# A change to a kernel

A Trainium2 kernel in raw Bass. Each change is traced through the code before it is run; then its result is given, and at the end why.

## The inputs

The reference program's inputs, by name, type and shape:

~~~text
x: float32 [32, 32, 256]
itok_B_0_7: int32 [32]
fside_8xS_0: float32 [8, 32]
L0_cond_weights: float32 [8, 32, 32]
L0_attn_W_qkv: float32 [256, 768]
L0_attn_b_qkv: float32 [768]
L0_attn_W_out: float32 [256, 256]
L0_attn_b_out: float32 [256]
L0_cond2_Wg: float32 [256, 1024]
L0_cond2_Wu: float32 [256, 1024]
L0_cond2_Wd: float32 [1024, 256]
L0_cond2_Ag: float32 [8, 256, 16]
L0_cond2_Bg: float32 [8, 16, 1024]
L0_cond2_Au: float32 [8, 256, 16]
L0_cond2_Bu: float32 [8, 16, 1024]
L0_cond2_Ad: float32 [8, 1024, 16]
L0_cond2_Bd: float32 [8, 16, 256]
L0_ffn_W1: float32 [1024, 256]
L0_ffn_W2: float32 [256, 1024]
L0_ffn_W3: float32 [1024, 256]
~~~

## The kernel

This version passes the check below. Parts that the changes do not touch are left out, as marked.

~~~python
from contextlib import ExitStack
import numpy as np
import concourse.bass as bass
from concourse import mybir
F32 = mybir.dt.float32
F32R = mybir.dt.float32r
BF16 = mybir.dt.bfloat16
I32 = mybir.dt.int32
ALU = mybir.AluOpType
ACT = mybir.ActivationFunctionType
AX = mybir.AxisListType
P = 128
B, T, D = 32, 32, 256
TOK = B * T
HALVES = 2
NG = TOK // P
HT = TOK // HALVES
BH = B // HALVES
SLOTS = P // T
GROUPS = BH // SLOTS
DC = D // P
NH, DH = 16, 16
PAIRS = P // (2 * DH)
QUADS = PAIRS // 2
QR = P // QUADS
TILES_S = DC * QUADS
TILES_Y = DC * SLOTS // 2
N, R = 8, 16
H = 1024
HC = H // P
SCALE = 1.0 / DH
MASKED = -1e30
C_CAUSAL = 0
C_NROW = C_CAUSAL + T
C_NCOL = C_NROW + N
C_PCOL = C_NCOL + 1
C_PAR = C_PCOL + 1
C_FOUR = C_PAR + 2
C_ODD = C_FOUR + 4
C_SLOT = C_ODD + 2
C_COND = C_SLOT + SLOTS
C_FSIDE = C_COND + T * N
C_BIAS = C_FSIDE + T
C_END = C_BIAS + 4 * DC
B_Q, B_K, B_V, B_O = (C_BIAS + i * DC for i in range(4))
W_Q, W_K, W_V, W_OUT, W_A, W_GU = 0, 1, 2, 3, 4, 5
W_D0 = W_GU + HC
W_AD, W_D1, W_BD = W_D0 + 1, W_D0 + 2, W_D0 + 3
W_F = W_BD + 1
BATCHES = W_F + HC
COLS = ([DC * DC * P] * 5 + [(DC + 1) * 2 * P] * HC + [HC * P] * 3 + [DC * P] + [DC * 2 * P] * HC)
RING = 6144
STAGES = 3
STAGE_COLS = max(COLS)
STARTS = [sum(COLS[:i]) for i in range(BATCHES)]
def ring_places():
    places, live, at = [], [], 0
    for n, cols in enumerate(COLS):
        if at + cols > RING:
            at = 0
        need = max([m + 1 for m, lo, hi in live if lo < at + cols and at < hi], default=0)
        live = [(m, lo, hi) for m, lo, hi in live if m + 1 > need] + [(n, at, at + cols)]
        places.append((at, need))
        at += cols
    return places
PLACES = ring_places()
WARM_UP = 12
KEEP_WARM = (4, 2, 8, 4)
def psum_tiles():
    names = [("xc", s, c) for s in range(HALVES) for c in range(DC)]
    def qk(s):
        return [(name, s, m) for m in range(DC) for name in ("q", "k")]
    def v(s):
        return [("v", s, j) for j in range(GROUPS // 2)]
    def scores(s):
        return [("s", s, i) for i in range(TILES_S)]
    def values(s, c):
        return [("y", s, 2 * c + i) for i in range(2)]
    names += qk(0) + v(0) + scores(0) + qk(1) + v(1) + scores(1)
    names += values(0, 0) + values(0, 1) + values(1, 0) + values(1, 1) + [("fold", 0, j) for j in range(4)]
    names += [("o", s, m) for s in range(HALVES) for m in range(DC)]
    names += [("z", s, a) for s in range(HALVES) for a in range(2)]
    names += [(a, s, m) for m in range(HC) for a in ("gate", "up") for s in range(HALVES)]
    names += [(a, s, 0) for a in ("d0", "zd", "d1") for s in range(HALVES)]
    names += [(a, s, m) for m in range(HC) for a in ("f1", "f3") for s in range(HALVES)]
    names += [("w2", s, m) for m in range(DC) for s in range(HALVES)]
    return {name: (n % 8, n // 8) for n, name in enumerate(names)}
TILES = psum_tiles()
LAST_USE = ([("q", 1, 1), ("k", 1, 1), ("v", 1, 1), ("o", 1, 1), ("z", 1, 1)]
            + [("up", 1, m) for m in range(HC)] + [("zd", 1, 0)] * 2 + [("d1", 1, 0)] * 2
            + [("f3", 1, m) for m in range(HC)])
GATED = [(name, s, m) for name in ("up", "f3") for m in range(HC) for s in range(HALVES)]
PRODUCTS = ([("z", s, a) for s in range(HALVES) for a in range(2)] + GATED[:2 * HC]
            + [("zd", s, 0) for s in range(HALVES)] + GATED[2 * HC:])
def build(nc, index, first, x_slots, w_stream, matrices, w2_t, x_feat, out):
    with ExitStack() as ctx:
        def sb(name, shape, dt=F32):
            return ctx.enter_context(nc.sbuf_tensor(name, shape, dt))
        def sem(name):
            return ctx.enter_context(nc.semaphore(name))
        const = sb("const", [P, C_END])
        matrix = sb("matrix", [P, 2 * P])
        index_i = sb("index_i", [P, NG + B], I32)
        index_f = sb("index_f", [P, NG + B])
        had = sb("had", [P, P], F32R)
# ... lines 106 to 111 left out
        cond_sel = sb("cond_sel", [P, NG, T])
        warm = sb("warm", [P, HT], BF16)
        k_bias = sb("k_bias", [P, DC, 4])
        ident_bf = sb("ident_bf", [P, P], BF16)
# ... lines 116 to 118 left out
        row_inv = sb("row_inv", [P, HALVES, TILES_S, 16])
        resid = sb("resid", [P, DC, TOK])
        raw = sb("raw", [P, STAGES, STAGE_COLS])
        tmp_a = sb("tmp_a", [P, 4, HT])
        tmp_b = sb("tmp_b", [P, 4, HT])
        w_hi = sb("w_hi", [P, RING], F32R)
        w_lo = sb("w_lo", [P, RING], F32R)
        with ExitStack() as folding:
            w2_fold = folding.enter_context(nc.sbuf_tensor("w2_fold", [P, 2, HC * D], F32))
        w2_hi = sb("w2_hi", [P, HC, D], F32R)
        w2_lo = sb("w2_lo", [P, HC, D], F32R)
        act_hi = sb("act_hi", [P, DC, TOK], F32R)
        act_lo = sb("act_lo", [P, DC, TOK], F32R)
        aux_hi = sb("aux_hi", [P, DC, TOK], F32R)
        aux_lo = sb("aux_lo", [P, DC, TOK], F32R)
        with ExitStack() as early:
            def eb(name, shape, dt=F32):
                return early.enter_context(nc.sbuf_tensor(name, shape, dt))
# ... lines 137 to 140 left out
        h_hi = sb("h_hi", [P, HC, TOK], F32R)
        h_lo = sb("h_lo", [P, HC, TOK], F32R)
# ... lines 143 to 156 left out
        banks = [ctx.enter_context(nc.psum_tensor(f"bank{i}", [P, HT], F32)) for i in range(8)]
        index_loaded = sem("index_loaded")
        const_loaded = sem("const_loaded")
        matrix_loaded = sem("matrix_loaded")
# ... lines 161 to 165 left out
        w_lo_made = sem("w_lo_made")
        bank_full = [sem(f"bank_full{i}") for i in range(8)]
        bank_free = [sem(f"bank_free{i}") for i in range(8)]
        setup = sem("setup")
# ... lines 170 to 200 left out
        y_split = sem("y_split")
        x1_hi_made = sem("x1_hi_made")
        x1_split = sem("x1_split")
        prod_hi_made = sem("prod_hi_made")
        prod_split = sem("prod_split")
        y2_hi_made = sem("y2_hi_made")
        out_made = sem("out_made")
        out_stored = sem("out_stored")
        Z, GU, ZD, FF = 0, 4, 4 + 2 * HC, 6 + 2 * HC
        LAST = FF + 2 * HC
        def tile(name, s, m):
            return banks[TILES[name, s, m][0]]
        def wait_full(eng, name, s, m):
            bank, before = TILES[name, s, m]
            eng.wait_ge(bank_full[bank], before + 1)
        def full(ins, name, s, m):
            ins.then_inc(bank_full[TILES[name, s, m][0]], 1)
        def free(ins, name, s, m):
            ins.then_inc(bank_free[TILES[name, s, m][0]], 1)
        def wait_read(eng, name, s, m):
            bank, before = TILES[name, s, m]
            eng.wait_ge(bank_free[bank], before + 1)
        def half(s):
            return slice(s * HT, (s + 1) * HT)
        def y_cols(s, i):
            return q_t[:, i // 2, half(s)].rearrange("p (g j n) -> p j g n", g=GROUPS, j=SLOTS // 2)[:, i % 2]
        def y_part(s, i, h):
            return tile("y", s, i)[:, h * 2 * P:(h + 1) * 2 * P].rearrange("p (g n) -> p g n", g=GROUPS)
        def f32(ap):
            return ap.bitcast(F32)
        block = ctx.enter_context(nc.Block())
        @block.sync
        def _(sp):
            sp.dma_start(index_i[:, :], index).then_inc(index_loaded, 16)
            sp.dma_start(const[:, :], first).then_inc(const_loaded, 16)
            def load_weights(n):
                if n >= STAGES:
                    sp.wait_ge(w_lo_made, n - STAGES + 1)
                sp.dma_start(raw[:, n % STAGES, 0:COLS[n]], w_stream[:, STARTS[n]:STARTS[n] + COLS[n]])\
                  .then_inc(raw_loaded[n % STAGES], 16)
            for n in range(STAGES):
                load_weights(n)
            sp.dma_start(matrix[:, :], matrices).then_inc(matrix_loaded, 16)
            sp.dma_start(tmp_b[:, :, :], w2_t.rearrange("p (j n) -> p j n", j=4)).then_inc(w2_loaded, 16)
            sp.dma_start(resid[:, :, :], x_feat).then_inc(resid_loaded, 16)
            for n in range(STAGES, BATCHES):
                load_weights(n)
            for j in range(4):
                m, s = j // HALVES, j % HALVES
                sp.wait_ge(out_made, j + 1)
                sp.dma_start(out[m * P:(m + 1) * P, half(s)], tmp_b[:, (LAST + j) % 4, :])\
                  .then_inc(out_stored, 16)
            sp.wait_ge(out_stored, 4 * 16)
        @block.tensor
        def _(pe):
            def claim(name, s, m):
                bank, before = TILES[name, s, m]
                if before:
                    pe.wait_ge(bank_free[bank], before)
                return banks[bank]
            def weights(n):
                pe.wait_ge(w_lo_made, n + 1)
                at = PLACES[n][0]
                return w_hi[:, at:at + COLS[n]], w_lo[:, at:at + COLS[n]]
            def unit(w, u):
                return w[0][:, u * P:(u + 1) * P], w[1][:, u * P:(u + 1) * P]
            def both(tiles, w, xs, start, stop):
                last = []
                for ps, (x_hi, _) in zip(tiles, xs):
                    pe.matmul(ps[:, :], w[0], x_hi, start=start, stop=False)
                for ps, (_, x_lo) in zip(tiles, xs):
                    pe.matmul(ps[:, :], w[0], x_lo, start=False, stop=False)
                for ps, (x_hi, _) in zip(tiles, xs):
                    last.append(pe.matmul(ps[:, :], w[1], x_hi, start=False, stop=stop))
                return last
            def rows(hi, lo, c, ss=(0, 1)):
                return [(hi[:, c, half(s)], lo[:, c, half(s)]) for s in ss]
            pe.wait_ge(warm_made, 1)
            for _ in range(WARM_UP):
                pe.matmul(banks[7][:, :], warm[:, 0:P], warm[:, :], start=True, stop=True)
            for s in range(HALVES):
                for c in range(DC):
                    ps = claim("xc", s, c)
                    if c == 0:
                        pe.wait_ge(blk_made, s + 1)
                        pe.wait_ge(x_loaded[s], 16)
                    for g in range(GROUPS):
                        n = s * GROUPS + g
                        pe.matmul(ps[:, g * P:(g + 1) * P], x_slot[:, n, c * P:(c + 1) * P], cond_blk[:, n],
                                  start=(g == 0), stop=False, skip_group_check=True)
                    if s == 0 and c == 0:
                        pe.wait_ge(ones_made, 1)
                        pe.wait_ge(fbias_made, 2)
                    for fb in (fb_hi, fb_lo):
                        last = pe.matmul(ps[:, :], ones[:, :], fb[:, s * BH:(s + 1) * BH, :], start=False,
                                         stop=fb is fb_lo, skip_group_check=True)
                    full(last, "xc", s, c)
            def qk(s):
                for c in range(DC):
                    wait_read(pe, "xc", s, c)
                for m in range(DC):
                    for name, n in (("q", W_Q), ("k", W_K)):
                        w = weights(n)
                        ps = claim(name, s, m)
                        for c in range(DC):
                            last = both([ps], unit(w, m * DC + c), rows(act_hi, act_lo, c, [s]),
                                        c == 0, c == DC - 1)
                        full(last[0], name, s, m)
# ... lines 309 to 342 left out
            def fold():
                pe.wait_ge(had_made, 1)
                for j in range(4):
                    ps = claim("fold", 0, j)
                    pe.wait_ge(w2_raw_split, j + 1)
                    pe.matmul(ps[:, :], had[:, :], w2_hi[:, 2 * j:2 * j + 2, :], start=True, stop=False)
                    full(pe.matmul(ps[:, :], had[:, :], w2_lo[:, 2 * j:2 * j + 2, :], start=False, stop=True),
                         "fold", 0, j)
# ... lines 351 to 370 left out
            def project(s):
                w = weights(W_OUT)
                for m in range(DC):
                    ps = claim("o", s, m)
                    pe.wait_ge(y_split, DC * (s + 1))
                    for c in range(DC):
                        last = both([ps], unit(w, m * DC + c), rows(aux_hi, aux_lo, c, [s]), c == 0, c == DC - 1)
                    full(last[0], "o", s, m)
            def adapters_in(s):
                w = weights(W_A)
                for a in range(2):
                    ps = claim("z", s, a)
                    pe.wait_ge(x1_split, DC * (s + 1))
                    for c in range(DC):
                        last = both([ps], unit(w, a * DC + c), rows(act_hi, act_lo, c, [s]), c == 0, c == DC - 1)
                    full(last[0], "z", s, a)
            qk(0)
            v(0)
# ... lines 389 to 401 left out
            for m in range(HC):
                w = weights(W_GU + m)
                for a, name in enumerate(("gate", "up")):
                    tiles = [claim(name, s, m) for s in range(HALVES)]
                    for c in range(DC):
                        both(tiles, unit(w, a * (DC + 1) + c), rows(act_hi, act_lo, c), c == 0, False)
                    pe.wait_ge(z_split, 4)
                    last = both(tiles, unit(w, a * (DC + 1) + DC), rows(aux_hi, aux_lo, a), False, True)
                    for s in range(HALVES):
                        full(last[s], name, s, m)
            down = {}
            for name, n in (("d0", W_D0), ("zd", W_AD), ("d1", W_D1)):
                w = weights(n)
                tiles = down[name] = [claim(name, s, 0) for s in range(HALVES)]
                for k in range(HC):
                    pe.wait_ge(prod_split, GU - 4 + 2 * k + 2)
                    last = both(tiles, unit(w, k), rows(h_hi, h_lo, k), k == 0, name == "zd" and k == HC - 1)
                if name == "zd":
                    for s in range(HALVES):
                        full(last[s], name, s, 0)
            w = weights(W_BD)
            pe.wait_ge(prod_split, ZD - 4 + 2)
            for s in range(HALVES):
                for m, name in enumerate(("d0", "d1")):
                    last = both([down[name][s]], unit(w, m), rows(aux_hi, aux_lo, 0, [s]), False, True)
                    full(last[0], name, s, 0)
            for m in range(HC):
                w = weights(W_F + m)
                for a, name in enumerate(("f1", "f3")):
                    tiles = [claim(name, s, m) for s in range(HALVES)]
                    for ss in ([0], [1]) if m == 0 and a == 0 else ([0, 1],):
                        for s in ss:
                            wait_read(pe, "d0", s, 0)
                            wait_read(pe, "d1", s, 0)
                        for c in range(DC):
                            last = both([tiles[s] for s in ss], unit(w, a * DC + c),
                                        rows(act_hi, act_lo, c, ss), c == 0, c == DC - 1)
                        for s, ins in zip(ss, last):
                            full(ins, name, s, m)
            pe.wait_ge(w2_split, 4)
            for m in range(DC):
                tiles = [claim("w2", s, m) for s in range(HALVES)]
                if m == DC - 1:
                    steps = [[0], [1]]
                else:
                    steps = [[0, 1]]
                for ss in steps:
                    for k in range(HC):
                        pe.wait_ge(prod_split, FF - 4 + 2 * k + 2)
                        w = (w2_hi[:, k, m * P:(m + 1) * P], w2_lo[:, k, m * P:(m + 1) * P])
                        last = both([tiles[s] for s in ss], w, rows(h_hi, h_lo, k, ss), k == 0, k == HC - 1)
                    for s, ins in zip(ss, last):
                        full(ins, "w2", s, m)
        @block.scalar
        def _(act):
            for s in range(HALVES):
                act.dma_start(x_slot[:, s * GROUPS:(s + 1) * GROUPS, :],
                              x_slots[:, s * GROUPS:(s + 1) * GROUPS, :]).then_inc(x_loaded[s], 16)
            def split_weights(n):
                act.wait_ge(raw_loaded[n % STAGES], 16 * (n // STAGES + 1))
                at, need = PLACES[n]
                if need:
                    wait_full(act, *LAST_USE[need - 1])
                act.activation(w_hi[:, at:at + COLS[n]], raw[:, n % STAGES, 0:COLS[n]], ACT.Copy)\
                   .then_inc(w_hi_made, 1)
            split_weights(W_Q)
            split_weights(W_K)
            split_weights(W_V)
            for s in range(HALVES):
                for c in range(DC):
                    wait_full(act, "xc", s, c)
                    act.activation(act_hi[:, c, half(s)], tile("xc", s, c)[:, :], ACT.Copy)\
                       .then_inc(xc_hi_made, 1)
            def evacuate_qk(s):
                act.wait_ge(k_bias_made, 1)
                for m in range(DC):
                    wait_full(act, "q", s, m)
                    free(act.activation(q_t[:, m, half(s)], tile("q", s, m)[:, :], ACT.Identity,
                                        bias=const[:, B_Q + m:B_Q + m + 1]), "q", s, m)
                    wait_full(act, "k", s, m)
                    for e in range(2):
                        act.activation(k_x[:, s, m, :, e], tile("k", s, m)[:, :].rearrange(
                            "p (b t) -> p b t", t=T), ACT.Identity, scale=four[:, e:e + 1],
                            bias=k_bias[:, m, e:e + 1]).then_inc(keys_first, 1)
            def evacuate_v(s):
                for j in range(GROUPS // 2):
                    wait_full(act, "v", s, j)
                    g = s * GROUPS + 2 * j
                    free(act.activation(v_tok[:, g:g + 2, :], tile("v", s, j)[:, :].rearrange(
                        "p (g d) -> p g d", g=2), ACT.Copy), "v", s, j)
            def exps(s, *tiles):
                for i in tiles:
                    wait_read(act, "s", s, i)
                    act.activation(prob[:, s, i], prob[:, s, i], ACT.Exp, scale=SCALE).then_inc(exp_made, 1)
            def spread_slots(s, *tiles):
                for i in tiles:
                    n = TILES_S * s + i
                    act.wait_ge(turned, n + 1)
                    act.activation(prob_t[:, s, i, :, 1], prob_t[:, s, i, :, 0], ACT.Copy,
                                   scale=slot_of_pair[:, 1:2]).then_inc(spread, 1)
            for j in range(4):
                act.wait_ge(w2_loaded, 16)
                act.activation(w2_hi[:, 2 * j:2 * j + 2, :].rearrange("p k d -> p (k d)"), tmp_b[:, j, :],
                               ACT.Copy).then_inc(w2_raw_hi, 1)
            evacuate_qk(0)
            evacuate_v(0)
            split_weights(W_OUT)
            split_weights(W_A)
            exps(0, 0, 1, 2, 3)
            evacuate_qk(1)
            spread_slots(0, 0, 1)
            evacuate_v(1)
            spread_slots(0, 2, 3)
            exps(1, 0, 1, 2)
            def even_heads(s, *tiles):
                for i in tiles:
                    wait_full(act, "y", s, i)
                    act.activation(y_cols(s, i), y_part(s, i, 0), ACT.Copy, scale=parity[:, 0:1])\
                       .then_inc(y_even, 1)
            def attention_hi(s):
                for c in range(DC):
                    for i in range(2):
                        wait_read(act, "y", s, 2 * c + i)
                    act.activation(aux_hi[:, c, half(s)], q_t[:, c, half(s)], ACT.Identity,
                                   bias=const[:, B_V + c:B_V + c + 1]).then_inc(y_hi_made, 1)
            spread_slots(1, 0, 1)
            exps(1, 3)
            even_heads(0, 0, 1, 2, 3)
            spread_slots(1, 2, 3)
            attention_hi(0)
            even_heads(1, 0, 1, 2, 3)
            for j in range(4):
                wait_full(act, "fold", 0, j)
                free(act.activation(w2_fold[:, 0, 2 * j * D:(2 * j + 2) * D],
                                    tile("fold", 0, j)[:, :], ACT.Copy), "fold", 0, j)
            attention_hi(1)
            split_weights(W_GU)
            split_weights(W_GU + 1)
            for s in range(HALVES):
                for m in range(DC):
                    wait_read(act, "o", s, m)
                    act.activation(act_hi[:, m, half(s)], resid[:, m, half(s)], ACT.Copy)\
                       .then_inc(x1_hi_made, 1)
            def product_hi(n, dst):
                wait_read(act, *PRODUCTS[n])
                act.activation(dst, tmp_b[:, n % 4, :], ACT.Copy).then_inc(prod_hi_made, 1)
            def silu(n, name, s, m):
                if n >= 4:
                    wait_read(act, *GATED[n - 4])
                wait_full(act, name, s, m)
                free(act.activation(tmp_a[:, n % 4, :], tile(name, s, m)[:, :], ACT.Silu), name, s, m)
            for n in range(4):
                product_hi(Z + n, aux_hi[:, n % 2, half(n // 2)])
            split_weights(W_GU + 2)
            for m in range(HC):
                for s in range(HALVES):
                    silu(2 * m + s, "gate", s, m)
                split_weights(W_GU + m + 3)
                for s in range(HALVES):
                    product_hi(GU + 2 * m + s, h_hi[:, m, half(s)])
            act.wait_ge(butterfly, 6)
            for j in range(4):
                act.activation(w2_hi[:, 2 * j:2 * j + 2, :].rearrange("p k d -> p (k d)"),
                               w2_fold[:, 1, 2 * j * D:(2 * j + 2) * D], ACT.Copy)\
                   .then_inc(w2_hi_made, 1)
            for s in range(HALVES):
                product_hi(ZD + s, aux_hi[:, 0, half(s)])
            split_weights(W_GU + HC + 3)
            split_weights(W_F)
            for s in range(HALVES):
                for m, name in enumerate(("d0", "d1")):
                    wait_full(act, name, s, 0)
                    act.activation(act_hi[:, m, half(s)], tile(name, s, 0)[:, :], ACT.Copy)\
                       .then_inc(y2_hi_made, 1)
            for m in range(HC):
                if m + 1 < HC:
                    split_weights(W_F + m + 1)
                for s in range(HALVES):
                    silu(2 * HC + 2 * m + s, "f1", s, m)
                for s in range(HALVES):
                    product_hi(FF + 2 * m + s, h_hi[:, m, half(s)])
        @block.vector
        def _(dve):
            dve.memset(warm[:, :], 0.0).then_inc(warm_made, 1)
            dve.wait_ge(index_loaded, 16)
            dve.tensor_copy(index_f[:, :], index_i[:, :]).then_inc(setup, 1)
            dve.wait_ge(const_loaded, 16)
            dve.wait_ge(setup, 1)
            dve.tensor_tensor(onehot_slot[:, :, :], idx_slot.unsqueeze(2).to_broadcast([P, NG, N]),
                              const[:, C_NROW:C_NROW + N].unsqueeze(1).to_broadcast([P, NG, N]),
                              ALU.is_equal).then_inc(setup, 1)
            dve.tensor_scalar(onehot_n[:, :], idx_row, const[:, C_PCOL:C_PCOL + 1], None,
                              ALU.is_equal).then_inc(onehot_n_made, 1)
            for s in range(HALVES):
                g = slice(s * GROUPS, (s + 1) * GROUPS)
                dve.wait_ge(setup, 2)
                dve.tensor_tensor(cond_prod[:, g], cond_all.unsqueeze(1).to_broadcast([P, GROUPS, T, N]),
                                  onehot_slot[:, g, :].unsqueeze(2).to_broadcast([P, GROUPS, T, N]),
                                  ALU.mult).then_inc(prod_cond, 1)
                dve.wait_ge(prod_cond, s + 1)
                dve.tensor_reduce(cond_sel[:, g], cond_prod[:, g], AX.X, ALU.add).then_inc(sel_made, 1)
                dve.wait_ge(sel_made, s + 1)
                dve.tensor_tensor(cond_blk[:, g], cond_sel[:, g].unsqueeze(2)
                                  .to_broadcast([P, GROUPS, SLOTS, T]),
                                  const[:, C_SLOT:C_SLOT + SLOTS].unsqueeze(1).unsqueeze(3)
                                  .to_broadcast([P, GROUPS, SLOTS, T]), ALU.mult).then_inc(blk_made, 1)
            dve.tensor_scalar(adapter_mask[:, :], idx_row, const[:, C_NCOL:C_NCOL + 1], None,
                              ALU.is_equal).then_inc(adapter_made, 1)
            dve.tensor_tensor(k_bias[:, :, :], const[:, B_K:B_K + DC].unsqueeze(2).to_broadcast([P, DC, 4]),
# ... lines 611 to 616 left out
            for s in range(HALVES):
                for c in range(DC):
                    dve.wait_ge(xc_hi_made, DC * s + c + 1)
                    free(dve.tensor_tensor(act_lo[:, c, half(s)], tile("xc", s, c)[:, :],
                                           f32(act_hi[:, c, half(s)]), ALU.subtract), "xc", s, c)
            def keys(s, m):
                dve.wait_ge(k_bias_made, 1)
                dve.wait_ge(keys_first, 2 * (DC * s + m) + 2)
                ps = tile("k", s, m)[:, :].rearrange("p (b t) -> p b t", t=T)
                for e in range(2, 4):
                    last = dve.tensor_scalar(k_x[:, s, m, :, e], ps, four[:, e:e + 1],
                                             k_bias[:, m, e:e + 1], ALU.mult, ALU.add)
                free(last, "k", s, m)
            def maxima(s, *tiles):
                for i in tiles:
                    n = TILES_S * s + i
                    wait_full(dve, "s", s, i)
                    ps = tile("s", s, i)[:, :].rearrange("p (r k) -> p r k", k=T)
                    dve.tensor_reduce(row_max[:, s, i, :], ps, AX.X, ALU.max).then_inc(max_made, 1)
                    dve.wait_ge(max_made, n + 1)
                    free(dve.tensor_tensor(prob[:, s, i], ps, row_max[:, s, i, :].unsqueeze(2)
                                           .to_broadcast([P, 16, T]), ALU.subtract), "s", s, i)
            def sums(s, *tiles):
                for i in tiles:
                    n = TILES_S * s + i
                    dve.wait_ge(exp_made, n + 1)
                    dve.tensor_reduce(row_sum[:, s, i, :], prob[:, s, i], AX.X, ALU.add).then_inc(sum_made, 1)
                    dve.wait_ge(sum_made, n + 1)
                    dve.reciprocal(row_inv[:, s, i, :], row_sum[:, s, i, :]).then_inc(inv_made, 1)
            def turn(s, *tiles):
                wait_full(dve, "s", s, TILES_S - 1)
                for i in tiles:
                    dve.wait_ge(normed, TILES_S * s + i + 1)
                    dve.transpose(prob_t[:, s, i, :, 0], prob[:, s, i]).then_inc(turned, 1)
# ... lines 651 to 682 left out
            def first_residual(s):
                for m in range(DC):
                    wait_full(dve, "o", s, m)
                    free(dve.scalar_tensor_tensor(out=resid[:, m, half(s)], in0=tile("o", s, m)[:, :],
                                                  scalar=const[:, B_O + m:B_O + m + 1],
                                                  in1=resid[:, m, half(s)], op0=ALU.add, op1=ALU.add), "o", s, m)
                for m in range(DC):
                    dve.wait_ge(x1_hi_made, DC * s + m + 1)
                    dve.tensor_tensor(act_lo[:, m, half(s)], resid[:, m, half(s)],
                                      f32(act_hi[:, m, half(s)]), ALU.subtract).then_inc(x1_split, 1)
            dve.wait_ge(resid_loaded, 16)
            first_residual(0)
            first_residual(1)
            def slot_free(n):
                if n >= 8:
                    dve.wait_ge(prod_split, n - 7)
            def mask_adapters(n, name, s, m):
                slot_free(n)
                wait_full(dve, name, s, m)
                free(dve.tensor_tensor(tmp_b[:, n % 4, :].rearrange("p (b t) -> p b t", t=T),
                                       tile(name, s, m)[:, :].rearrange("p (b t) -> p b t", t=T),
                                       adapter_mask[:, s * BH:(s + 1) * BH].unsqueeze(2)
                                       .to_broadcast([P, BH, T]), ALU.mult), name, s, m)
            def gated(n, silus, gate, name, s, m):
                slot_free(n)
                wait_read(dve, gate, s, m)
                wait_full(dve, name, s, m)
                free(dve.tensor_tensor(tmp_b[:, n % 4, :], tile(name, s, m)[:, :], tmp_a[:, silus % 4, :],
                                       ALU.mult), name, s, m)
            dve.wait_ge(w2_raw_split, 4)
            dve.wait_ge(adapter_made, 1)
            for s in range(HALVES):
                for a in range(2):
                    mask_adapters(Z + 2 * s + a, "z", s, a)
                for a in range(2):
                    n = Z + 2 * s + a
                    dve.wait_ge(prod_hi_made, n + 1)
                    dve.tensor_tensor(aux_lo[:, a, half(s)], tmp_b[:, n, :], f32(aux_hi[:, a, half(s)]),
                                      ALU.subtract).then_inc(z_split, 1)
            dve.wait_ge(z_split, 4)
# ... lines 723 to 726 left out
                mask_adapters(ZD + s, "zd", s, 0)
            for s in range(HALVES):
                for m, name in enumerate(("d0", "d1")):
                    dve.wait_ge(y2_hi_made, DC * s + m + 1)
                    free(dve.tensor_tensor(act_lo[:, m, half(s)], tile(name, s, 0)[:, :],
                                           f32(act_hi[:, m, half(s)]), ALU.subtract), name, s, 0)
            for m in range(HC):
                for s in range(HALVES):
                    gated(FF + 2 * m + s, 2 * HC + 2 * m + s, "f1", "f3", s, m)
            for m in range(DC):
                for s in range(HALVES):
                    n = LAST + m * HALVES + s
                    slot_free(n) if n - 4 < LAST else None
                    wait_full(dve, "w2", s, m)
                    dve.tensor_tensor(tmp_b[:, n % 4, :], tile("w2", s, m)[:, :], resid[:, m, half(s)],
                                      ALU.add).then_inc(out_made, 1)
        @block.gpsimd
        def _(pool):
            def weights_lo(n):
                at = PLACES[n][0]
                pool.wait_ge(w_hi_made, n + 1)
                pool.tensor_tensor(w_lo[:, at:at + COLS[n]], raw[:, n % STAGES, 0:COLS[n]],
                                   f32(w_hi[:, at:at + COLS[n]]), ALU.subtract).then_inc(w_lo_made, 1)
            pool.memset(f32(ones[:, :]), 1.0).then_inc(ones_made, 1)
            pool.wait_ge(const_loaded, 16)
# ... lines 752 to 755 left out
            for part, fb in ((f32(fs_hi[:, :]), fb_hi), (fs_lo[:, :], fb_lo)):
                if fb is fb_lo:
                    pool.wait_ge(fs_split, 2)
                pool.tensor_tensor(fb, onehot_n[0:N, :].unsqueeze(2).to_broadcast([N, B, T]),
                                   part.unsqueeze(1).to_broadcast([N, B, T]), ALU.mult).then_inc(fbias_made, 1)
            weights_lo(W_Q)
            weights_lo(W_K)
            weights_lo(W_V)
            for j in range(4):
                pool.wait_ge(w2_raw_hi, j + 1)
                hi, lo = (t[:, 2 * j:2 * j + 2, :].rearrange("p k d -> p (k d)") for t in (w2_hi, w2_lo))
                pool.tensor_tensor(lo, tmp_b[:, j, :], f32(hi), ALU.subtract).then_inc(w2_raw_split, 1)
            weights_lo(W_OUT)
            weights_lo(W_A)
            def butterflies(stage, t):
                if stage == 0 and t == 0:
                    for j in range(4):
                        wait_read(pool, "fold", 0, j)
                if stage:
                    pool.wait_ge(butterfly, 2 * stage)
                w = D << stage
                a, b = (w2_fold[:, (stage + x) % 2].rearrange("p (u t w) -> p t u w", t=2, w=w) for x in range(2))
                pool.tensor_tensor(b[:, t], a[:, 0], a[:, 1], ALU.subtract if t else ALU.add)\
                    .then_inc(butterfly, 1)
            def normalised(s, *tiles):
                for i in tiles:
                    n = TILES_S * s + i
                    pool.wait_ge(inv_made, n + 1)
                    pool.tensor_tensor(prob[:, s, i], prob[:, s, i], row_inv[:, s, i, :].unsqueeze(2)
                                       .to_broadcast([P, 16, T]), ALU.mult).then_inc(normed, 1)
            def spread_first(s, *tiles):
                for i in tiles:
                    pool.wait_ge(spread, TILES_S * s + i + 1)
                    pool.tensor_tensor(prob_t[:, s, i, :, 0], prob_t[:, s, i, :, 0],
                                       slot_of_pair[:, 0:1].unsqueeze(2).to_broadcast([P, 16, T]),
                                       ALU.mult).then_inc(prob_t_made[s][i // QUADS], 1)
            normalised(0, 0, 1, 2, 3)
            spread_first(0, 0, 1, 2, 3)
            normalised(1, 0, 1)
            spread_first(1, 0, 1)
            normalised(1, 2, 3)
            weights_lo(W_GU)
            weights_lo(W_GU + 1)
            def product_lo(n, hi, lo):
                pool.wait_ge(prod_hi_made, n + 1)
                pool.tensor_tensor(lo, tmp_b[:, n % 4, :], f32(hi), ALU.subtract).then_inc(prod_split, 1)
            weights_lo(W_GU + 2)
            for m in range(HC):
                weights_lo(W_GU + m + 3)
                if m < 6:
                    butterflies(m // 2, m % 2)
                for s in range(HALVES):
                    product_lo(GU + 2 * m + s, h_hi[:, m, half(s)], h_lo[:, m, half(s)])
            for j in range(4):
                pool.wait_ge(w2_hi_made, j + 1)
                hi, lo = (t[:, 2 * j:2 * j + 2, :].rearrange("p k d -> p (k d)") for t in (w2_hi, w2_lo))
                pool.tensor_tensor(lo, w2_fold[:, 1, 2 * j * D:(2 * j + 2) * D], f32(hi), ALU.subtract)\
                    .then_inc(w2_split, 1)
            for s in range(HALVES):
                product_lo(ZD + s, aux_hi[:, 0, half(s)], aux_lo[:, 0, half(s)])
            weights_lo(W_GU + HC + 3)
            for m in range(HC):
                weights_lo(W_F + m)
                if m:
                    for s in range(HALVES):
                        product_lo(FF + 2 * m - 2 + s, h_hi[:, m - 1, half(s)], h_lo[:, m - 1, half(s)])
            for s in range(HALVES):
                product_lo(FF + 2 * HC - 2 + s, h_hi[:, HC - 1, half(s)], h_lo[:, HC - 1, half(s)])
def first_array(cond_w, fside, b_qkv, b_out):
    p = np.arange(P)
    f = np.zeros((P, C_END), np.float32)
    f[:, C_CAUSAL:C_CAUSAL + T] = np.where(np.arange(T)[None, :] > (p % T)[:, None], MASKED, 0.0)
    f[:, C_NROW:C_NROW + N] = np.arange(N)
    f[:, C_NCOL] = p // R
    f[:, C_PCOL] = p
    f[:, C_PAR] = (p // DH) % 2 == 0
    f[:, C_PAR + 1] = (p // DH) % 2 == 1
    f[:, C_FOUR:C_FOUR + 4] = (p // DH)[:, None] % 4 == np.arange(4)
    f[:, C_ODD:C_ODD + 2] = (p // T)[:, None] % 2 == np.arange(2)
    f[:, C_SLOT:C_SLOT + SLOTS] = (p // T)[:, None] == np.arange(SLOTS)
    f[:, C_COND:C_COND + T * N] = np.tile(cond_w.transpose(1, 2, 0).reshape(T, T * N), (SLOTS, 1))
    f[0:N, C_FSIDE:C_FSIDE + T] = fside
    f[:, C_BIAS:] = np.concatenate([b_qkv, b_out]).reshape(4 * DC, P).T
    return f
def shape_matrices():
    p = np.arange(P)
    bits = np.array([[bin(i & j).count("1") for j in p] for i in p])
    return np.concatenate([np.where(bits % 2, -1.0, 1.0) / 32.0, np.eye(P)], axis=1).astype(np.float32)
def pack_weights(w_qkv, w_out, wg, wu, wd, ag, bg, au, bu, ad, bd, w1, w3):
    def k(w, m0, m1):
        return [w[c:c + P, m0:m1] for c in range(0, w.shape[0], P)]
    def flat_a(a):
        return a.transpose(1, 0, 2).reshape(a.shape[1], N * R)
    def flat_b(b):
        return b.reshape(N * R, b.shape[2])
# ... lines 851 to 864 left out
def kernel(x, itok_B_0_7, fside_8xS_0, L0_cond_weights, L0_attn_W_qkv, L0_attn_b_qkv, L0_attn_W_out,
# ... lines 866 to 868 left out
    from concourse.bass_utils import run_bass_kernel_spmd
    x, index = np.asarray(x), np.asarray(itok_B_0_7)
    arrays = {
        "index": np.concatenate([np.repeat(index.reshape(NG, SLOTS).T, T, axis=0), np.tile(index, (P, 1))],
# ... lines 873 to 885 left out
    for name in arrays:
        a = arrays[name] = np.ascontiguousarray(arrays[name])
        args.append(nc.dram_tensor(name, a.shape, mybir.dt.from_np(a.dtype), kind="ExternalInput").ap())
    args.append(nc.dram_tensor("out_feat", (D, TOK), F32, kind="ExternalOutput").ap())
# ... lines 890 to 893 left out
~~~

## The check

Each version is built for the chip and then run in the instruction-level simulator with its race detector on. The run must end, and the outputs must be finite and agree with the reference within bounds. A version can fail by a data race, a semaphore race, a deadlock, NaN or inf, wrong values, a read of memory that it has not written, or a refusal by the build. The simulator fills memory that was never written with NaN and refuses most reads of bytes that still belong to an earlier tile. The race detector takes semaphore waits and drains, with what follows from them, as order. Queue order serves between TensorE's matmuls and transposes, except in the row-tile case below; on another engine it does not order a compute instruction's write after an earlier compute instruction's read, whatever the distance. It also counts as data races, when nothing orders them, two engines on one PSUM bank and 32-partition quadrant, reads included; two matmuls from different row tiles of one tiling mode into one bank and quadrant; and two Pool instructions in which different Q7 cores both read or both write the same 16 partitions, the cores being counted from each operand's start partition. A wait on an engine's compute instruction covers its earlier compute instructions. Most reads of SBUF or PSUM bytes last written under another tensor's name are refused, padding included.

## Change 1, to the kernel above

~~~diff
--- before.py
+++ after.py
@@ -64,7 +64,8 @@
         at += cols
     return places
 PLACES = ring_places()
-WARM_UP = 12
+OUTS = [(0, 0, 0, HT), (0, 1, 0, HT), (1, 0, 0, HT), (1, 1, 0, HT // 2), (1, 1, HT // 2, HT)]
+WARM_UP = 14
 KEEP_WARM = (4, 2, 8, 4)
 def psum_tiles():
     names = [("xc", s, c) for s in range(HALVES) for c in range(DC)]
@@ -83,7 +84,7 @@
     names += [(a, s, m) for m in range(HC) for a in ("gate", "up") for s in range(HALVES)]
     names += [(a, s, 0) for a in ("d0", "zd", "d1") for s in range(HALVES)]
     names += [(a, s, m) for m in range(HC) for a in ("f1", "f3") for s in range(HALVES)]
-    names += [("w2", s, m) for m in range(DC) for s in range(HALVES)]
+    names += [("w2", j, 0) for j in range(len(OUTS))]
     return {name: (n % 8, n // 8) for n, name in enumerate(names)}
 TILES = psum_tiles()
 LAST_USE = ([("q", 1, 1), ("k", 1, 1), ("v", 1, 1), ("o", 1, 1), ("z", 1, 1)]
@@ -207,7 +208,6 @@
         out_made = sem("out_made")
         out_stored = sem("out_stored")
         Z, GU, ZD, FF = 0, 4, 4 + 2 * HC, 6 + 2 * HC
-        LAST = FF + 2 * HC
         def tile(name, s, m):
             return banks[TILES[name, s, m][0]]
         def wait_full(eng, name, s, m):
@@ -231,7 +231,6 @@
         block = ctx.enter_context(nc.Block())
         @block.sync
         def _(sp):
-            sp.dma_start(index_i[:, :], index).then_inc(index_loaded, 16)
             sp.dma_start(const[:, :], first).then_inc(const_loaded, 16)
             def load_weights(n):
                 if n >= STAGES:
@@ -245,12 +244,11 @@
             sp.dma_start(resid[:, :, :], x_feat).then_inc(resid_loaded, 16)
             for n in range(STAGES, BATCHES):
                 load_weights(n)
-            for j in range(4):
-                m, s = j // HALVES, j % HALVES
+            for j, (m, s, c0, c1) in enumerate(OUTS):
                 sp.wait_ge(out_made, j + 1)
-                sp.dma_start(out[m * P:(m + 1) * P, half(s)], tmp_b[:, (LAST + j) % 4, :])\
+                sp.dma_start(out[m * P:(m + 1) * P, s * HT + c0:s * HT + c1], tmp_b[:, min(j, 3), c0:c1])\
                   .then_inc(out_stored, 16)
-            sp.wait_ge(out_stored, 4 * 16)
+            sp.wait_ge(out_stored, len(OUTS) * 16)
         @block.tensor
         def _(pe):
             def claim(name, s, m):
@@ -430,30 +428,29 @@
                 for a, name in enumerate(("f1", "f3")):
                     tiles = [claim(name, s, m) for s in range(HALVES)]
                     for ss in ([0], [1]) if m == 0 and a == 0 else ([0, 1],):
-                        for s in ss:
-                            wait_read(pe, "d0", s, 0)
-                            wait_read(pe, "d1", s, 0)
                         for c in range(DC):
+                            for s in ss:
+                                wait_read(pe, f"d{c}", s, 0)
                             last = both([tiles[s] for s in ss], unit(w, a * DC + c),
                                         rows(act_hi, act_lo, c, ss), c == 0, c == DC - 1)
                         for s, ins in zip(ss, last):
                             full(ins, name, s, m)
             pe.wait_ge(w2_split, 4)
-            for m in range(DC):
-                tiles = [claim("w2", s, m) for s in range(HALVES)]
-                if m == DC - 1:
-                    steps = [[0], [1]]
-                else:
-                    steps = [[0, 1]]
-                for ss in steps:
-                    for k in range(HC):
-                        pe.wait_ge(prod_split, FF - 4 + 2 * k + 2)
-                        w = (w2_hi[:, k, m * P:(m + 1) * P], w2_lo[:, k, m * P:(m + 1) * P])
-                        last = both([tiles[s] for s in ss], w, rows(h_hi, h_lo, k, ss), k == 0, k == HC - 1)
-                    for s, ins in zip(ss, last):
-                        full(ins, "w2", s, m)
+            for js in ([0, 1], [2], [3], [4]):
+                tiles = [claim("w2", j, 0) for j in js]
+                for k in range(HC):
+                    pe.wait_ge(prod_split, FF - 4 + 2 * k + 2)
+                    m = OUTS[js[0]][0]
+                    w = (w2_hi[:, k, m * P:(m + 1) * P], w2_lo[:, k, m * P:(m + 1) * P])
+                    xs = [[h[:, k, s * HT + c0:s * HT + c1] for h in (h_hi, h_lo)]
+                          for _, s, c0, c1 in (OUTS[j] for j in js)]
+                    outs = [ps[:, c0:c1] for ps, (_, _, c0, c1) in zip(tiles, (OUTS[j] for j in js))]
+                    last = both(outs, w, xs, k == 0, k == HC - 1)
+                for j, ins in zip(js, last):
+                    full(ins, "w2", j, 0)
         @block.scalar
         def _(act):
+            act.dma_start(index_i[:, :], index).then_inc(index_loaded, 16)
             for s in range(HALVES):
                 act.dma_start(x_slot[:, s * GROUPS:(s + 1) * GROUPS, :],
                               x_slots[:, s * GROUPS:(s + 1) * GROUPS, :]).then_inc(x_loaded[s], 16)
@@ -507,10 +504,12 @@
             evacuate_v(0)
             split_weights(W_OUT)
             split_weights(W_A)
+            split_weights(W_GU)
             exps(0, 0, 1, 2, 3)
             evacuate_qk(1)
             spread_slots(0, 0, 1)
             evacuate_v(1)
+            split_weights(W_GU + 1)
             spread_slots(0, 2, 3)
             exps(1, 0, 1, 2)
             def even_heads(s, *tiles):
@@ -530,13 +529,11 @@
             spread_slots(1, 2, 3)
             attention_hi(0)
             even_heads(1, 0, 1, 2, 3)
+            attention_hi(1)
             for j in range(4):
                 wait_full(act, "fold", 0, j)
                 free(act.activation(w2_fold[:, 0, 2 * j * D:(2 * j + 2) * D],
                                     tile("fold", 0, j)[:, :], ACT.Copy), "fold", 0, j)
-            attention_hi(1)
-            split_weights(W_GU)
-            split_weights(W_GU + 1)
             for s in range(HALVES):
                 for m in range(DC):
                     wait_read(act, "o", s, m)
@@ -568,14 +565,15 @@
                 product_hi(ZD + s, aux_hi[:, 0, half(s)])
             split_weights(W_GU + HC + 3)
             split_weights(W_F)
+            split_weights(W_F + 1)
             for s in range(HALVES):
                 for m, name in enumerate(("d0", "d1")):
                     wait_full(act, name, s, 0)
                     act.activation(act_hi[:, m, half(s)], tile(name, s, 0)[:, :], ACT.Copy)\
                        .then_inc(y2_hi_made, 1)
             for m in range(HC):
-                if m + 1 < HC:
-                    split_weights(W_F + m + 1)
+                if m + 2 < HC:
+                    split_weights(W_F + m + 2)
                 for s in range(HALVES):
                     silu(2 * HC + 2 * m + s, "f1", s, m)
                 for s in range(HALVES):
@@ -733,13 +731,10 @@
             for m in range(HC):
                 for s in range(HALVES):
                     gated(FF + 2 * m + s, 2 * HC + 2 * m + s, "f1", "f3", s, m)
-            for m in range(DC):
-                for s in range(HALVES):
-                    n = LAST + m * HALVES + s
-                    slot_free(n) if n - 4 < LAST else None
-                    wait_full(dve, "w2", s, m)
-                    dve.tensor_tensor(tmp_b[:, n % 4, :], tile("w2", s, m)[:, :], resid[:, m, half(s)],
-                                      ALU.add).then_inc(out_made, 1)
+            for j, (m, s, c0, c1) in enumerate(OUTS):
+                wait_full(dve, "w2", j, 0)
+                dve.tensor_tensor(tmp_b[:, min(j, 3), c0:c1], tile("w2", j, 0)[:, c0:c1],
+                                  resid[:, m, s * HT + c0:s * HT + c1], ALU.add).then_inc(out_made, 1)
         @block.gpsimd
         def _(pool):
             def weights_lo(n):
@@ -767,6 +762,7 @@
                 pool.tensor_tensor(lo, tmp_b[:, j, :], f32(hi), ALU.subtract).then_inc(w2_raw_split, 1)
             weights_lo(W_OUT)
             weights_lo(W_A)
+            weights_lo(W_GU)
             def butterflies(stage, t):
                 if stage == 0 and t == 0:
                     for j in range(4):
@@ -794,7 +790,6 @@
             normalised(1, 0, 1)
             spread_first(1, 0, 1)
             normalised(1, 2, 3)
-            weights_lo(W_GU)
             weights_lo(W_GU + 1)
             def product_lo(n, hi, lo):
                 pool.wait_ge(prod_hi_made, n + 1)
@@ -814,13 +809,13 @@
             for s in range(HALVES):
                 product_lo(ZD + s, aux_hi[:, 0, half(s)], aux_lo[:, 0, half(s)])
             weights_lo(W_GU + HC + 3)
+            weights_lo(W_F)
+            weights_lo(W_F + 1)
             for m in range(HC):
-                weights_lo(W_F + m)
-                if m:
-                    for s in range(HALVES):
-                        product_lo(FF + 2 * m - 2 + s, h_hi[:, m - 1, half(s)], h_lo[:, m - 1, half(s)])
-            for s in range(HALVES):
-                product_lo(FF + 2 * HC - 2 + s, h_hi[:, HC - 1, half(s)], h_lo[:, HC - 1, half(s)])
+                if m + 2 < HC:
+                    weights_lo(W_F + m + 2)
+                for s in range(HALVES):
+                    product_lo(FF + 2 * m + s, h_hi[:, m, half(s)], h_lo[:, m, half(s)])
 def first_array(cond_w, fside, b_qkv, b_out):
     p = np.arange(P)
     f = np.zeros((P, C_END), np.float32)
~~~

### Trace

1. Hunks in order.
- `OUTS` has five (m, s, c0, c1) pieces; `WARM_UP` goes from 12 to 14 (bank 7, `warm`).
- `psum_tiles`: "w2" has five tiles instead of four. `LAST` is removed.
- SP: the `index_i` load leaves SP. Stores become five, from `tmp_b[:, min(j, 3), c0:c1]`, with a final wait of 80.
- PE, f1/f3: the d0/d1 waits move into the c loop. PE, w2: steps are [0, 1], [2], [3], [4] on column ranges.
- ACT: gains the index DMA; splits of W_GU, W_GU+1 and W_F+1 come earlier; `attention_hi(1)` precedes the fold evacuation; the FF loop splits W_F+m+2.
- DVE: the output loop runs over `OUTS`, without `slot_free`.
- Pool: `weights_lo(W_GU)`, W_F and W_F+1 come earlier; FF `product_lo` loses its one-trip delay.

2. Warm-up and index. The extra warm matmuls write bank 7 in PE queue order, before the first tile of bank 7 (number 7, k,0,1). The index DMA still increments `index_loaded` by 16, and DVE waits for it before `tensor_copy(index_f...)`. Nothing printed used `const_loaded` as proof of the index load. Closed.

3. PSUM numbers. With GROUPS=4 and TILES_S=4: xc 0-3; qk, v and s of both halves 4-23; y 24-31; fold 32-35; o 36-39; z 40-43; gate/up 44-75; d0 76-77, zd 78-79, d1 80-81; f1/f3 82-113; w2 114-118. The w2 tiles take banks 2, 3, 4, 5, 6, each with before=14. Their predecessors are 106-110: f1 and f3 of m=6, then f1,0,7. `silu` frees f1 and `gated` frees f3, each once. The new fifth tile waits for `bank_free[6]` to reach 14, met by the silu of f1,0,7. That silu waits on nothing from w2. No cycle.

4. w2 matmuls. j=0 and 1 both have m=0, so the shared weight `OUTS[js[0]][0]` is right; j=2, 3, 4 have m=1. j=3 uses h columns 512:768 and PSUM 0:256 of bank 5; j=4 uses 768:1024 and 256:512 of bank 6. Each shape is 128 x 256 on both sides. `both` unpacks the two-item lists and slices each AP again with `ps[:, :]`. Could j=4's `start` erase j=3's sums? The PSUM page of the Trainium skill says the clear covers the whole 2 KiB bank, but the halves lie in different banks, with one group per bank. Columns read by DVE are exactly those written. While DVE reads bank 5, PE writes bank 6. Closed.

5. Removed `slot_free` at the output. Is `tmp_b` still being read when DVE overwrites it? The last products are n=34..37, in slots 2, 3, 0, 1. Output j=0 overwrites slot 0, holding product 36. `product_lo` increments run 16 for GU, 2 for ZD, 16 for FF: 34 in all. PE at k=7 waits `FF - 4 + 2 * k + 2` = 18+14+2 = 34 before the matmul that raises bank_full. So `wait_full(dve, "w2", j, 0)` follows every Pool subtraction. Pool waited `prod_hi_made` n+1 = 38 for the last one, so the ACT reads are covered too. The removed waits asked for only 31 to 34. Closed by the PE wait.

6. Stores. j=3 writes slot 3 columns 0:256, j=4 columns 256:512; the store of j=3 reads only the first half while DVE writes the second. DRAM ranges are disjoint and cover the 256 x 1024 output. `out_made` comes from DVE alone, in order, to 5; SP waits j+1. `out_stored` reaches 80 only when all five stores are complete. Closed.

7. d0/d1 waits. f1, m=0, ss=[0], c=0 waits for d0,0 read: `bank_free[4]` at 10. That is the DVE subtraction writing `act_lo[:, 0, half(0)]`, itself after `y2_hi_made`, so `act_hi[:, 0]` is ready. c=1 waits for d1,0 before touching index 1. ss=[1] repeats this. f1 m=0 writes banks 2 and 3 while DVE may still read d1 in banks 0 and 1: no shared bank. Later trips find the waits met. Closed.

8. Split order. ACT now does 0,1,2,3,4,5 | 6 | 7 | 8..15 | 16,17,18 | 19..24. Pool gives the same sequence, with 5 after A, 6 after `normalised(1, 2, 3)`, then 16,17,18 and 19+m. Counts therefore match `n + 1` in `w_hi_made` and `w_lo_made`, up to 25.

9. Ring. Places: 5 at 2560, 6 at 3328, 7 at 4096, 8 at 4864 (all need 0); 9 at 0 (need 2); 16 at 0 (need 10); 17 at 256 (need 0, its overlap with 9 covered by 16's wait); 18 at 768:1280 (need 11); 19 at 1280 (need 12); 21 at 2304 (need 13); 22 at 2816 (need 14); 24 at 3840 (need 15). Does early split 18 overwrite live weights? It waits `LAST_USE[10]`, up,1,5, which ends batch 10. Batch 11 starts at 1536, beyond 1280. Split 22 waits zd,1,0, after d0's uses of batch 13. Pool's w_lo writes follow through `w_hi_made`. Closed.

10. Raw stages and deadlock. Load n waits for `w_lo_made` n-2. Split 5 needs load 5, which needs `weights_lo(2)`, early on Pool. Split 6 needs `weights_lo(3)`, before Pool's first `normalised`. Split 18 needs `weights_lo(15)`, in the last GU trip. In FF, split 19+m needs `weights_lo(16+m)`: at m=0 that is 16, before the loop; at m=5, batch 24 needs 21, issued at Pool trip 2. Pool's early `weights_lo(17)` and `weights_lo(18)` wait on ACT splits that precede the y2 reads and need no FF product. Closed.

11. FF products. At trip m Pool waits for ACT's split 19+m, issued before that trip's silus, then for `product_hi` of the same m. DVE's `slot_free` needs product n-4, two trips back, which Pool now delivers sooner. At m=6 and 7 there is no weight wait. Each h_lo write follows `gated` on f3, whose matmuls follow d1, so old h reads are over. No cycle.

12. Fold after `attention_hi(1)`. `attention_hi(1)` needs y,1,* read, in banks 4 to 7; fold is in banks 0 to 3 and claims after y,0,*. The DVE odd-head lines and the PE sequence are partly left out; nothing printed makes y,1 freeing depend on fold evacuation. `even_heads(1, ...)` still precedes both. aux_hi half 1 is written while `project(0)` reads half 0. The `w2_fold` bytes share space with w2_hi and w2_lo, but each evacuation still follows its fold matmuls, and butterflies wait for all four fold reads. Closed on the printed lines.

13. Weighing. No fault is found. The riskiest new access is the output write into `tmp_b` without `slot_free`; PE's `prod_split` wait at 34 before each bank_full closes it. The residual doubt is the left-out attention order around fold. The forecast is a pass.

Verdict before the run: it passes the check (chance of passing: 92 in 100).

### Result

The version passed the check.

## Why change 1 passed

A near version failed with a data race:

~~~text
PsumBankConflict: PSUM bank conflict (core 0): DVE READ(bank5) and the earlier PE WRITE(bank5) both use PSUM bank 5, partitions 0-31, and nothing orders them: the earlier instruction is PE instruction #1223 and engine DVE is only synchronized with PE instructions through #1204.
Prior Instruction I-1667 :  PE Matmult wait:S[prod_split]>=32 out=[dt.float32@bank5_set+256:[[512, 128], [1, 256]]] in=[dt.float32r@h_hi_set+6912:[[8192, 128], [1, 256]], dt.float32r@w2_hi_set+1664:[[2048, 128], [1, 128]]] start_tensor_calc=False stop_tensor_calc=False tile_size=(128, 128) tile_position=(0, 0) 
[cut]
~~~

From that version to this one (the hunks that bear on the fault; 10 others are left out):

~~~diff
--- before.py
+++ after.py
@@ -65,5 +65,5 @@
     return places
 PLACES = ring_places()
-PIECES = (slice(0, HT // 2), slice(HT // 2, HT))
+OUTS = [(0, 0, 0, HT), (0, 1, 0, HT), (1, 0, 0, HT), (1, 1, 0, HT // 2), (1, 1, HT // 2, HT)]
 WARM_UP = 14
 KEEP_WARM = (4, 2, 8, 4)
@@ -85,5 +85,5 @@
     names += [(a, s, 0) for a in ("d0", "zd", "d1") for s in range(HALVES)]
     names += [(a, s, m) for m in range(HC) for a in ("f1", "f3") for s in range(HALVES)]
-    names += [("w2", s, m) for m in range(DC) for s in range(HALVES)]
+    names += [("w2", j, 0) for j in range(len(OUTS))]
     return {name: (n % 8, n // 8) for n, name in enumerate(names)}
 TILES = psum_tiles()
@@ -441,17 +437,16 @@
                             full(ins, name, s, m)
             pe.wait_ge(w2_split, 4)
-            for m in range(DC):
-                tiles = [claim("w2", s, m) for s in range(HALVES)]
-                steps = [(0, 1, slice(0, HT))] + [(1, 2, c) for c in PIECES] if m == DC - 1 else \
-                    [(0, HALVES, slice(0, HT))]
-                for s0, s1, cols in steps:
-                    for k in range(HC):
-                        pe.wait_ge(prod_split, FF - 4 + 2 * k + 2)
-                        w = (w2_hi[:, k, m * P:(m + 1) * P], w2_lo[:, k, m * P:(m + 1) * P])
-                        last = both([tiles[s][:, cols] for s in range(s0, s1)], w,
-                                    [(h_hi[:, k, half(s)][:, cols], h_lo[:, k, half(s)][:, cols])
-                                     for s in range(s0, s1)], k == 0, k == HC - 1)
-                    for s, ins in zip(range(s0, s1), last):
-                        full(ins, "w2", s, m)
+            for js in ([0, 1], [2], [3], [4]):
+                tiles = [claim("w2", j, 0) for j in js]
+                for k in range(HC):
+                    pe.wait_ge(prod_split, FF - 4 + 2 * k + 2)
+                    m = OUTS[js[0]][0]
+                    w = (w2_hi[:, k, m * P:(m + 1) * P], w2_lo[:, k, m * P:(m + 1) * P])
+                    xs = [[h[:, k, s * HT + c0:s * HT + c1] for h in (h_hi, h_lo)]
+                          for _, s, c0, c1 in (OUTS[j] for j in js)]
+                    outs = [ps[:, c0:c1] for ps, (_, _, c0, c1) in zip(tiles, (OUTS[j] for j in js))]
+                    last = both(outs, w, xs, k == 0, k == HC - 1)
+                for j, ins in zip(js, last):
+                    full(ins, "w2", j, 0)
         @block.scalar
         def _(act):
@@ -736,13 +732,8 @@
                 for s in range(HALVES):
                     gated(FF + 2 * m + s, 2 * HC + 2 * m + s, "f1", "f3", s, m)
-            for m in range(DC):
-                for s in range(HALVES):
-                    n = LAST + m * HALVES + s
-                    slot_free(n)
-                    bank, before = TILES["w2", s, m]
-                    for c, cols in enumerate(PIECES if n == LAST + 3 else [slice(0, HT)]):
-                        dve.wait_ge(bank_full[bank], before + c + 1)
-                        dve.tensor_tensor(tmp_b[:, n % 4, cols], tile("w2", s, m)[:, cols],
-                                          resid[:, m, half(s)][:, cols], ALU.add).then_inc(out_made, 1)
+            for j, (m, s, c0, c1) in enumerate(OUTS):
+                wait_full(dve, "w2", j, 0)
+                dve.tensor_tensor(tmp_b[:, min(j, 3), c0:c1], tile("w2", j, 0)[:, c0:c1],
+                                  resid[:, m, s * HT + c0:s * HT + c1], ALU.add).then_inc(out_made, 1)
         @block.gpsimd
         def _(pool):
~~~

The easiest place to break is the last output tile, now computed in two column pieces. PE writes the second piece while DVE reads the first. In the near version both pieces were column slices of tile ("w2", 1, 1), number 117, in bank 5. DVE's `dve.wait_ge(bank_full[bank], before + c + 1)` released the first read after piece one.

The message fits: DVE was synchronized through PE #1204, while #1223 wrote `bank5_set+256`. That is the first matmul of k=6 of the second piece, eighteen matmuls after k=0's first, with `prod_split>=32`. Disjoint columns do not help: the check's rule, named in the message, counts bank and 32-partition quadrant, and the Trainium skill's PSUM page says the same.

This version has `names += [("w2", j, 0) for j in range(len(OUTS))]`, so j=3 is tile 117 in bank 5 and j=4 is tile 118 in bank 6. `claim("w2", j, 0)` and `wait_full(dve, "w2", j, 0)` then use separate banks and semaphores. Bank 6's previous user, f1,0,7, is awaited by `claim`.

The dropped `slot_free` is covered: PE waits for `prod_split` 34 at k=7 before it raises any w2 bank's full. A chip run of either version is not run.

The trace in hindsight. The forecast was right. Step 4 decided it: "While DVE reads bank 5, PE writes bank 6" is the separation that the near version lacked. Step 3's tile numbers (114-118, banks 2 to 6), step 5's 34 increments and step 9's ring places recount correctly. Two side remarks are false, though no conclusion rests on them. Step 1 says that Pool's W_F and W_F+1 come earlier, but `weights_lo(17)` and `weights_lo(18)` already ran in a row before the first FF `product_lo`; it is batches 19 to 24 that move ahead by one product pair. Step 11 says that Pool now delivers the FF products sooner, but each pair of trips 0 to 5 now stands behind one more `weights_lo` in Pool's order; the absence of a cycle rests on ACT's order, which step 11 gives correctly. The last step ranked the `tmp_b` overwrite as riskiest; that order is sound through the wait for 34, but the near run shows the bank split was the sharper risk. Step 12 rested partly on left-out DVE and PE lines around the fold; the pass settles that doubt for the simulator only.

To carry over. When a PSUM result is cut into column pieces so that its reader can start early, check that each piece has its own bank, with its own full count, or that the writer waits for the read of one piece before it writes the next, because an access to other columns of one bank and quadrant still conflicts when nothing orders the two.
